# A change to a kernel

A Trainium2 kernel in raw Bass. Each change is traced through the code before it is run; then its result is given, and at the end why.

## The inputs

From the reference program:

~~~python
kernel_name = 'mk_adj_ffn_d1_adj_r2_10da6a'
_drawn_inputs = setup_inputs
def setup_inputs(seed: int=0):
    np.random.seed(seed)
    _w = jnp.asarray
    def _rec_inputs():
        import jax
        import jax.numpy as jnp
        _gk = jax.random.key(seed)
        x = -0.0002928 + 1 * jax.random.normal(jax.random.fold_in(_gk, 1), (128, 64, 128), jnp.float32)
        _a = jax.random.bernoulli(jax.random.fold_in(_gk, 2), 0.125, (64, 64))
        _a = jnp.logical_or(_a, jnp.swapaxes(_a, -1, -2))
        _a = jnp.logical_or(_a, jnp.eye(64, dtype=bool))
        adj = _a.astype(jnp.int32)
        return (x, adj)
    x, adj = _rec_inputs()
    def _L0_gnn_setup():
        import jax, jax.numpy as jnp
        import numpy as np
        ALPHA = 0.2
        key = jax.random.key(seed)
        k1, k2, k3, k4 = jax.random.split(key, 4)
        B, N, Din, Dout = (8, 1024, 128, 128)
        h = jax.random.normal(k1, (B, N, Din), dtype=jnp.float32)
        adj = jax.random.randint(k2, (N, N), 0, 2, dtype=jnp.int32)
        w_bound = float(np.sqrt(6.0 / (Din + Dout)))
        a_bound = float(np.sqrt(6.0 / (2 * Dout + 1)))
        W = jax.random.uniform(k3, (Din, Dout), dtype=jnp.float32, minval=-w_bound, maxval=w_bound)
        a = jax.random.uniform(k4, (2 * Dout, 1), dtype=jnp.float32, minval=-a_bound, maxval=a_bound)
        return {'h': h, 'adj': adj, 'W': W, 'a': a}
    _L0_gnn_all = _L0_gnn_setup()
    _L0_gnn_in = {k: v for k, v in _L0_gnn_all.items() if k in ('W', 'a')}
    del _L0_gnn_all
    def _L0_ffn_setup():
        import jax, jax.numpy as jnp
        import numpy as np
        B, S, D, H, E, K = (8, 4096, 128, 512, 8, 2)
        key = jax.random.key(seed)
        ks = jax.random.split(key, 7)
        s_in = 1.0 / np.sqrt(D)
        s_hid = 1.0 / np.sqrt(H)
        return {'x': jax.random.normal(ks[0], (B, S, D), dtype=jnp.float32), 'Wg': jax.random.uniform(ks[1], (E, D), jnp.float32, -s_in, s_in), 'bg': jax.random.uniform(ks[2], (E,), jnp.float32, -s_in, s_in), 'W1': jax.random.uniform(ks[3], (E, H, D), jnp.float32, -s_in, s_in), 'b1': jax.random.uniform(ks[4], (E, H), jnp.float32, -s_in, s_in), 'W2': jax.random.uniform(ks[5], (E, D, H), jnp.float32, -s_hid, s_hid), 'b2': jax.random.uniform(ks[6], (E, D), jnp.float32, -s_hid, s_hid)}
    _L0_ffn_all = _L0_ffn_setup()
    _L0_ffn_in = {k: v for k, v in _L0_ffn_all.items() if k in ('Wg', 'bg', 'W1', 'b1', 'W2', 'b2')}
    del _L0_ffn_all
    return {'x': x, 'adj': adj, 'L0_gnn_W': _L0_gnn_in['W'], 'L0_gnn_a': _L0_gnn_in['a'], 'L0_ffn_Wg': _L0_ffn_in['Wg'], 'L0_ffn_bg': _L0_ffn_in['bg'], 'L0_ffn_W1': _L0_ffn_in['W1'], 'L0_ffn_b1': _L0_ffn_in['b1'], 'L0_ffn_W2': _L0_ffn_in['W2'], 'L0_ffn_b2': _L0_ffn_in['b2']}
def setup_inputs(seed=0):
    import zlib
    import numpy as np
    out = dict(_drawn_inputs(seed))
    spreads = {}
    factors = {'L0_ffn_b1': 4.006, 'L0_ffn_b2': 3.186}
    for name, (base, spread) in spreads.items():
        noise = np.random.default_rng([zlib.crc32(name.encode()), seed]).standard_normal(out[name].shape)
        drawn = base * np.exp(spread * noise) if base else spread * noise
        out[name] = jnp.asarray(drawn.astype(out[name].dtype))
    for name, factor in factors.items():
        out[name] = (out[name] * factor).astype(out[name].dtype)
    return out
~~~

## The kernel

This version passes the check below. Parts that the changes do not touch are left out, as marked.

~~~python
import concourse.bass as bass
from concourse import mybir
from contextlib import ExitStack
F32 = mybir.dt.float32
F32R = mybir.dt.float32r
BF16 = mybir.dt.bfloat16
I32 = mybir.dt.int32
U32 = mybir.dt.uint32
ALU = mybir.AluOpType
ACT = mybir.ActivationFunctionType
AX = mybir.AxisListType.X
P = 128
NODES = 64
TOKENS = 128 * NODES
D = 128
H = 512
E = 8
SUB = 4
GROUP = SUB * P
GROUPS = TOKENS // GROUP
HC = H // P
WEIGHT, ID = D, D + 1
ROW = D + 2
CAP = TOKENS + GROUP
EPS = 1e-5
SLOPE = 0.2
BATCHES = [slice(0, 1), slice(1, 4), slice(4, 8), slice(8, 12), slice(12, GROUPS)]
BATCH = 4
FULL = TOKENS // GROUP
BUFS = 4
QUADS = 7
STAGES = 5
MASKED = -1e30
META = 4
FIRST = 1
C_IDENT = 0
C_BEFORE = C_IDENT + P
C_EXPERT = C_BEFORE + P
C_BASE = C_EXPERT + 2 * SUB * E
C_TOKEN = C_BASE + SUB * E
C_PAD = C_TOKEN + 2 * SUB
C_FULL = C_PAD + SUB
C_END = C_FULL + FULL
def shape_constants(np):
    c = np.zeros((P, C_END), np.float32)
    c[:, C_IDENT:C_IDENT + P] = np.eye(P)
    c[:, C_BEFORE:C_BEFORE + P] = np.triu(np.ones((P, P)), 1)
    c[:, C_EXPERT:C_BASE] = np.tile(np.arange(E), 2 * SUB)
    c[:, C_BASE:C_TOKEN] = np.tile(np.arange(E) * CAP, SUB)
    for k in range(2):
        c[:, C_TOKEN + k * SUB:C_TOKEN + (k + 1) * SUB] = (np.arange(SUB)[None, :] * P + np.arange(P)[:, None]
                                                           + k * TOKENS - GROUP)
    c[:, C_PAD:C_FULL] = 2 * TOKENS + np.arange(P)[:, None] * SUB + np.arange(SUB)[None, :]
    c[:, C_FULL:C_END] = GROUP * (np.arange(FULL) + 1)
    return c
def gnn_moe_kernel(nc, x, adj, w, wt, a, wg_t, bg, w1_t, b1_t, w2_t, b2_t, consts, out):
    ctx = ExitStack()
    with ctx:
        def sb(name, shape, dt=F32):
            return ctx.enter_context(nc.sbuf_tensor(name, shape, dt))
        def sem(name):
            return ctx.enter_context(nc.semaphore(name))
        slots = nc.dram_tensor("expert_slots", [E * CAP, ROW], F32, kind="Internal").ap()
        moe_rows = nc.dram_tensor("moe_rows", [2 * TOKENS + GROUP, D], F32, kind="Internal").ap()
        moe_groups = moe_rows[0:2 * TOKENS, :].rearrange("(k g s p) d -> k g p s d", k=2, s=SUB, p=P)
        x_groups = x.rearrange("(g s p) d -> g p s d", s=SUB, p=P)
        out_groups = out.rearrange("(g s p) d -> g p s d", s=SUB, p=P)
        cst = sb("cst", [P, C_END])
        ident = cst[:, C_IDENT:C_IDENT + P]
        expert_no = cst[:, C_EXPERT:C_BASE].rearrange("p (k s e) -> p k s e", k=2, s=SUB)
        ident_b = sb("ident_b", [P, P], BF16)
        before_b = sb("before_b", [P, P], BF16)
        ones_b = sb("ones_b", [P, P], BF16)
        minus_half = sb("minus_half", [P, BATCH, SUB])
        act_scratch = sb("act_scratch", [P, 1])
        pool_scratch = sb("pool_scratch", [P, 1])
        w_sb = sb("w_sb", [P, D])
# ... lines 78 to 80 left out
        w_a = sb("w_a", [P, 2, P])
        adj_i = sb("adj_i", [P, P], I32)
        mask_b = sb("mask_b", [P, SUB, P], BF16)
        wg_sb = sb("wg_sb", [P, E])
        bg_sb = sb("bg_sb", [P, E])
        b1_sb = sb("b1_sb", [P, E, HC])
        b2_sb = sb("b2_sb", [P, E])
        w1_raw = sb("w1_raw", [P, E, H])
        w2_raw = sb("w2_raw", [P, E, HC, D])
        w1_hi = sb("w1_hi", [P, E, H], F32R)
        w1_lo = sb("w1_lo", [P, E, H], F32R)
        w2_hi = sb("w2_hi", [P, E, HC, D], F32R)
        w2_lo = sb("w2_lo", [P, E, HC, D], F32R)
        pad_rows = sb("pad_rows", [P, SUB, ROW])
        x_all = sb("x_all", [P, GROUPS, SUB, D])
# ... lines 96 to 117 left out
        u = sb("u", [P, SUB, D])
        xr = sb("xr", [P, SUB, D])
        xn2 = [sb(f"xn2_{q}", [P, SUB, D]) for q in range(2)]
        rows = [sb(f"rows{q}", [P, 2, SUB, ROW]) for q in range(2)]
        xn2_t = sb("xn2_t", [P, GROUP])
        logit = sb("logit", [P, SUB, E])
        top = sb("top", [P, SUB, 8])
        top_i = sb("top_i", [P, SUB, 8], U32)
        gap = sb("gap", [P, SUB])
        gap_e = sb("gap_e", [P, SUB])
        gap_1 = sb("gap_1", [P, SUB])
        top_f = sb("top_f", [P, 2, SUB])
        chosen = sb("chosen", [P, 2, SUB, E])
        chosen_b = sb("chosen_b", [P, SUB, E], BF16)
        base = sb("base", [P, SUB, E])
        rank = sb("rank", [P, SUB, E])
        slot_p = sb("slot_p", [P, 2, SUB, E])
        slot_i = [sb(f"slot_i{q}", [P, 2 * SUB], I32) for q in range(2)]
        token_f = sb("token_f", [P, 2, SUB])
        count_f = sb("count_f", [P, GROUPS + 1, E])
        count_i = sb("count_i", [P, E], I32)
        blocks_f = sb("blocks_f", [P, E])
        blocks_i = sb("blocks_i", [P, E], I32)
        blocks_r = sb("blocks_r", [P, E])
        blocks_m = sb("blocks_m", [P, E])
        ones8 = sb("ones8", [P, E])
        until_f = sb("until_f", [P, E])
        until_i = sb("until_i", [P, E + 2], I32)
        pairs_f = sb("pairs_f", [P, 1])
        short = sb("short", [P, FULL, 2, GROUPS // 2])
        due_f = sb("due_f", [P, FULL, 2])
        due_i = sb("due_i", [P, FULL, 2], I32)
        xs = sb("xs", [P, SUB, ROW])
        xh = sb("xh", [P, GROUP], F32R)
        xl = sb("xl", [P, GROUP], F32R)
        meta = sb("meta", [P, META, SUB, 2])
        hr = [v[:, :, :].rearrange("p s d -> p (s d)") for v in (z, score, prob, prob_t)]
        hh = sb("hh", [P, HC, GROUP], F32R)
        hl = sb("hl", [P, HC, GROUP], F32R)
        yb = sb("yb", [P, GROUP])
        ys = [hrelu, hexp, u, xr]
        ysi = [sb(f"ysi{b}", [P, SUB], I32) for b in range(BUFS)]
        def moe_in(k, g):
            raw, high = ((w1_raw, w1_hi), (w2_raw, w2_hi))[k]
            part = raw[:, g, :] if g < E else high[:, g - E, :].bitcast(F32)
            return part if k == 0 else part.rearrange("p c d -> p (c d)")
        bank = [ctx.enter_context(nc.psum_tensor(f"bank{n}", [P, 512], F32)) for n in range(8)]
        ps_t1, ps_z, ps_wh, ps_tp, ps_av, ps_t3, ps_route, ps_setup = bank
        ps_gate, ps_rank, ps_count = ps_route[:, 0:SUB * E], ps_setup[:, 0:SUB * E], ps_setup[:, 64:64 + E]
        ps_h = bank[0:4]
        ps_x, ps_y, ps_yt = bank[4:7]
        c_w = sem("c_w")
        c_wt = sem("c_wt")
        c_a = sem("c_a")
        c_adj0 = sem("c_adj0")
        c_adj1 = sem("c_adj1")
        c_cst = sem("c_cst")
        c_wg = sem("c_wg")
# ... lines 176 to 218 left out
        x2_ok = sem("x2_ok")
        xn2_ok = sem("xn2_ok")
        xn2_ps = sem("xn2_ps")
        xn2_t_ok = sem("xn2_t_ok")
        gate_ps = sem("gate_ps")
        logit_ok = sem("logit_ok")
        top_ok = sem("top_ok")
        topi_ok = sem("topi_ok")
        gap_ok = sem("gap_ok")
        gape_ok = sem("gape_ok")
        gap1_ok = sem("gap1_ok")
        topf_ok = sem("topf_ok")
        p1_ok = sem("p1_ok")
        p2_ok = sem("p2_ok")
        chosen_ok = sem("chosen_ok")
        chosenb_ok = sem("chosenb_ok")
        rowid_ok = sem("rowid_ok")
        rowx_ok = sem("rowx_ok")
        rowp_ok = sem("rowp_ok")
        rank_ps = sem("rank_ps")
        rank_ok = sem("rank_ok")
        met = sem("met")
        slotp_ok = sem("slotp_ok")
        token_ok = sem("token_ok")
        slot_ok = sem("slot_ok")
        base_ok = sem("base_ok")
        count_ok = sem("count_ok")
        blocks_ok = sem("blocks_ok")
        table_ok = sem("table_ok")
        pads_out = sem("pads_out")
# ... lines 249 to 251 left out
        xl_ok = sem("xl_ok")
        meta_ok = sem("meta_ok")
        h_ps = sem("h_ps")
        r_ok = sem("r_ok")
        hh_even_ok = sem("hh_even_ok")
        hh_odd_ok = sem("hh_odd_ok")
        hl_ok = sem("hl_ok")
        y_ps = sem("y_ps")
        yb_ok = sem("yb_ok")
        yt_ps = sem("yt_ps")
        ys_ok = sem("ys_ok")
        stood = sem("stood")
        sum_ok = sem("sum_ok")
        final_ok = sem("final_ok")
        out_ok = sem("out_ok")
        due_met = sem("due_met")
        moe_got = [sem(f"moe_got{g}") for g in range(GROUPS)]
        x_in, rows_out = ([sem(f"{n}{q}") for q in range(2)] for n in ("x_in", "rows_out"))
        scattered = [sem(f"scattered{b}") for b in range(BUFS)]
        def tiles(ap):
            return ap[:, :].rearrange("p (t j) -> p t j", t=SUB)
        def later(n):
            return not isinstance(n, int) or n > 0
        def by_steps(eng, step):
            def at(t):
                step(t, [t - n if 0 <= t - n < GROUPS else None for n in range(STAGES)], t % 2, t // 2)
            for t in range(6):
                at(t)
            with eng.Fori(3, GROUPS // 2) as m:
                for q in range(2):
                    step(2 * m + q, [2 * m + (q - n) for n in range(STAGES)], q, m)
            for t in range(GROUPS, GROUPS + STAGES - 1):
                at(t)
        def block_bounds(eng):
            eng.wait_ge(table_ok, 1)
            return [0] + [eng.value_load(until_i[0:1, e:e + 1], min_val=1, max_val=TOKENS * 2 // GROUP + E)
                          for e in range(E)]
        def pairs_and_rest(eng):
            eng.wait_ge(table_ok, 1)
            return [eng.value_load(until_i[0:1, E + n:E + n + 1], min_val=1, max_val=most) for n, most in ((0, E), (1, 2))]
        def all_sent(eng, pairs, rest):
            for b in range(2):
                eng.wait_ge(scattered[b], pairs * (16 * SUB) + 16 * SUB * QUADS)
            eng.wait_ge(scattered[2], rest * (16 * SUB) + 16 * SUB * QUADS)
            eng.wait_ge(scattered[3], 16 * SUB * (QUADS + 1))
        block = ctx.enter_context(nc.Block())
        @block.sync
        def _(sp):
            sp.dma_start(a_sb[:, :], a).then_inc(c_a, 16)
            sp.dma_start(cst[:, :], consts).then_inc(c_cst, 16)
            sp.dma_start(x_all[:, 0, :, :], x_groups[0]).then_inc(x_in[0], 16)
            sp.dma_start(wt_sb[:, :], wt).then_inc(c_wt, 16)
            sp.wait_ge(int_zeros, 1)
            sp.dma_start(adj_i[0:NODES, 0:NODES], adj).then_inc(c_adj0, 16)
            sp.dma_start(adj_i[NODES:P, NODES:P], adj).then_inc(c_adj1, 16)
            sp.dma_start(w_sb[:, :], w).then_inc(c_w, 16)
            sp.dma_start(x_all[:, 1, :, :], x_groups[1]).then_inc(x_in[1], 16)
            sp.dma_start(wg_sb[:, :], wg_t).then_inc(c_wg, 16)
            sp.dma_start(bg_sb[:, :], bg.partition_broadcast(P)).then_inc(c_bg, 16)
            with sp.Fori(1, GROUPS // 2) as m:
                for q in range(2):
                    sp.wait_ge(x_in[q], 16 * m)
                    sp.dma_start(x_all[:, bass.ds(2 * m + q, 1), :, :],
                                 x_groups[bass.ds(2 * m + q, 1)].rearrange("g p s d -> p g s d")).then_inc(x_in[q], 16)
            sp.dma_start(w1_raw[:, :, :], w1_t).then_inc(c_w1, 16)
            sp.dma_start(w2_raw[:, :, :, :], w2_t).then_inc(c_w2, 16)
            sp.dma_start(b1_sb[:, :, :], b1_t).then_inc(c_b1, 16)
            sp.dma_start(b2_sb[:, :], b2_t).then_inc(c_b2, 16)
            def pass_on(m, q):
                g = 2 * m + q
                xn2_due, sent, passed = [v if isinstance(v, int) else nc.snap(v) for v in
                                         (SUB * g + SUB, 16 * 2 * SUB * m, 32 * g)]
                sp.wait_ge(xn2_ok, xn2_due)
                if later(m):
                    sp.wait_ge(rows_out[q], sent)
                if later(g):
                    sp.wait_ge(rowx_ok, passed)
                for k in range(2):
                    sp.dma_start(rows[q][:, k, :, 0:D], xn2[q][:, :, :]).then_inc(rowx_ok, 16)
            for q in range(2):
                pass_on(0, q)
# ... lines 333 to 343 left out
            def load_block(first_row, i):
                sp.wait_ge(xs_ps, i + FIRST)
                sp.wait_ge(meta_ok, i + FIRST)
                sp.dma_start(xs[:, :, :], slots[bass.ds(first_row, GROUP), :].rearrange("(p s) r -> p s r", s=SUB)
                             ).then_inc(xs_in, 16)
            with sp.Fori(0, bounds[1]) as i:
                own = nc.s_assert_within(i, 0, FULL - 1, skip_runtime_bounds_check_because="an expert has at most TOKENS tokens")
                for q in range(2):
                    due = sp.value_load(due_i[0:1, bass.ds(own, 1), q], min_val=16 * 2 * SUB, max_val=16 * 2 * SUB * (GROUPS // 2))
                    sp.wait_ge(rows_out[q], due)
                    sp.sem_inc(due_met, 1)
                load_block(own * GROUP, i)
            for q in range(2):
                sp.wait_ge(rows_out[q], 16 * 2 * SUB * (GROUPS // 2))
            for e in range(1, E):
                with sp.Fori(bounds[e], bounds[e + 1]) as i:
                    row = nc.s_assert_within((i - bounds[e]) * GROUP + e * CAP, e * CAP, (e + 1) * CAP - GROUP,
                                             skip_runtime_bounds_check_because="an expert has at most TOKENS tokens")
                    load_block(row, i)
            load_block(0, bounds[E])
            pairs, rest = pairs_and_rest(sp)
            all_sent(sp, pairs, rest)
            for g in range(GROUPS):
                for k in range(2):
                    sp.dma_start(moe_in(k, g).rearrange("p (s d) -> p s d", s=SUB), moe_groups[k, g]).then_inc(moe_got[g], 16)
            for g in range(GROUPS):
                sp.wait_ge(final_ok, g + 1)
                sp.dma_start(out_groups[g], x_all[:, g, :, :]).then_inc(out_ok, 16)
            sp.wait_ge(out_ok, 16 * GROUPS)
        @block.gpsimd
        def _(pool):
            nc.gpsimd.memset(adj_i[:, :], 0).then_inc(int_zeros, 1)
            nc.gpsimd.memset(minus_half[:, :, :], -0.5)
            nc.gpsimd.memset(pad_rows[:, :, :], 0.0).then_inc(row_zeros, 1)
            pool.wait_ge(c_cst, 16)
            pool.wait_ge(row_zeros, 1)
            nc.gpsimd.tensor_copy(pad_rows[:, :, ID].bitcast(I32), cst[:, C_PAD:C_FULL]).then_inc(pads_ok, 1)
            def first_rstd(b):
                n = BATCHES[b].stop - BATCHES[b].start
                pool.wait_ge(var1_ok, b + 1)
                nc.gpsimd.tensor_tensor(rstd1[:, BATCHES[b], :], var1[:, BATCHES[b], :], minus_half[:, 0:n, :], ALU.pow
                                        ).then_inc(rstd1_ok, 1)
            def step(t, groups, q, m):
                _, _, gx, _, gr = groups
                if isinstance(t, int) and t == 0:
                    first_rstd(0)
                if gx is not None:
                    pool.wait_ge(var2_ok, gx + 1)
                    if later(gx):
                        pool.wait_ge(xn2_ok, SUB * gx)
                    nc.gpsimd.tensor_tensor(rstd2[:, :], var2[:, :], minus_half[:, 0, :], ALU.pow).then_inc(rstd2_ok, 1)
                if isinstance(t, int) and t + 1 < len(BATCHES):
                    first_rstd(t + 1)
                if gr is not None:
                    pool.wait_ge(slot_ok, gr + 1)
                    pool.wait_ge(rowx_ok, 32 * (gr + 1))
                    pool.sem_inc(stood, 1)
                    for k in range(2):
                        for j in range(SUB):
                            nc.gpsimd.indirect_dma_start(
                                out=slots, out_offset=bass.IndirectOffsetOnAxis(
                                    ap=slot_i[q][:, k * SUB + j:k * SUB + j + 1], axis=0),
                                in_=rows[q][:, k, j, :], in_offset=None).then_inc(rows_out[q], 16)
            by_steps(pool, step)
            pairs, rest = pairs_and_rest(pool)
            def send_rows(i, b):
                pool.wait_ge(ys_ok, i + (FIRST + 2))
                pool.sem_inc(stood, 1)
                for t in range(SUB):
                    nc.gpsimd.indirect_dma_start(
                        out=moe_rows, out_offset=bass.IndirectOffsetOnAxis(ap=ysi[b][:, t:t + 1], axis=0),
                        in_=ys[b][:, t, :], in_offset=None).then_inc(scattered[b], 16)
            with pool.Fori(0, QUADS) as m:
                for b in range(BUFS):
                    send_rows(BUFS * m + b, b)
            with pool.Fori(0, pairs) as n:
                for b in range(2):
                    send_rows(2 * n + (BUFS * QUADS + b), b)
            with pool.Fori(0, rest) as r:
                send_rows(2 * pairs + r + BUFS * QUADS, 2)
            send_rows(2 * pairs + rest + BUFS * QUADS, 3)
            all_sent(pool, pairs, rest)
        @block.scalar
        def _(act):
            act.wait_ge(c_cst, 16)
            nc.scalar.copy(act_scratch[:, :], cst[:, 0:1]).then_inc(yb_ok, FIRST)
            def high_halves(e):
                act.wait_ge(c_w1, 16)
                act.wait_ge(c_w2, 16)
                nc.scalar.copy(w1_hi[:, bass.ds(e, 1), :].rearrange("p e h -> p (e h)"),
                               w1_raw[:, bass.ds(e, 1), :].rearrange("p e h -> p (e h)"))
                nc.scalar.copy(w2_hi[:, bass.ds(e, 1), :, :].rearrange("p e c d -> p (e c d)"),
                               w2_raw[:, bass.ds(e, 1), :, :].rearrange("p e c d -> p (e c d)")).then_inc(hi_ok, 1)
            act.wait_ge(wa_ps, 1)
            nc.scalar.copy(w_a[:, :, :], ps_setup[:, 0:2 * P].rearrange("p (k j) -> p k j", k=2)).then_inc(wa_ok, 1)
            def step(t, groups, q, m):
# ... lines 440 to 457 left out
                if gl is not None:
                    act.wait_ge(gap_ok, gl + 1)
                    nc.scalar.activation(gap_e[:, :], gap[:, :], ACT.Exp).then_inc(gape_ok, 1)
                if g1 is not None:
# ... lines 462 to 500 left out
            def round_x(i):
                act.wait_ge(xs_ps, i + FIRST + 1)
                nc.scalar.copy(xh[:, :], ps_x[:, :]).then_inc(xh_ok, 1)
# ... lines 504 to 518 left out
        def _(dve):
# ... lines 520 to 527 left out
            nc.vector.tensor_copy(token_f[:, :, :], cst[:, C_TOKEN:C_PAD].rearrange("p (k s) -> p k s", k=2))
            nc.vector.tensor_copy(base[:, :, :], cst[:, C_BASE:C_TOKEN].rearrange("p (t e) -> p t e", t=SUB)).then_inc(base_ok, 1)
            dve.wait_ge(start_ok, 1)
            nc.vector.tensor_copy(meta[:, META - 1, :, 1].bitcast(I32), cst[:, C_PAD:C_FULL])
# ... lines 532 to 540 left out
            def first_stats(b):
                for g in range(BATCHES[b].start, BATCHES[b].stop):
                    dve.wait_ge(x_in[g % 2], 16 * (g // 2 + 1))
                    for j in range(SUB):
                        last = nc.vector.bn_stats(bn1[:, g - BATCHES[b].start, j, :], x_all[:, g, j, :])
                last.then_inc(stats1_ok, 1)
                dve.wait_ge(stats1_ok, b + 1)
                for g in range(BATCHES[b].start, BATCHES[b].stop):
                    for j in range(SUB):
                        last = nc.vector.bn_aggr(mv1[:, g, j, :], bn1[:, g - BATCHES[b].start, j, :])
                last.then_inc(aggr1_ok, 1)
                dve.wait_ge(aggr1_ok, b + 1)
                nc.vector.tensor_scalar(var1[:, BATCHES[b], :], mv1[:, BATCHES[b], :, 1], EPS, None, ALU.add).then_inc(var1_ok, 1)
            def step(t, groups, q, m):
                g0, g1, gx, gl, gr = groups
                if isinstance(t, int) and t == 0:
                    first_stats(0)
                if gr is not None:
                    dve.wait_ge(rank_ps, gr + 1)
                    dve.wait_ge(base_ok, gr + 1)
                    nc.vector.tensor_tensor(rank[:, :, :], ps_rank.rearrange("p (t e) -> p t e", t=SUB),
                                            base[:, :, :], ALU.add).then_inc(rank_ok, 1)
                    nc.vector.tensor_tensor(count_f[:, bass.ds(gr + 1, 1), :].rearrange("p g e -> p (g e)"), ps_count,
                                            count_f[:, bass.ds(gr, 1), :].rearrange("p g e -> p (g e)"), ALU.add
# ... lines 565 to 579 left out
                if gx is not None:
                    dve.wait_ge(hexp_ok, gx + 1)
                    nc.vector.tensor_scalar(u[:, :, :], hexp[:, :, :], 1.0, -1.0, ALU.min, ALU.add).then_inc(u_ok, 1)
                if gx is not None:
                    dve.wait_ge(u_ok, gx + 1)
                    nc.vector.tensor_tensor(x_all[:, bass.ds(gx, 1), :, :].rearrange("p g s d -> p (g s) d"),
                                            xr[:, :, :], u[:, :, :], ALU.add).then_inc(x2_ok, 1)
                if gr is not None:
                    dve.wait_ge(slotp_ok, gr + 1)
                    if later(m - 2):
                        dve.wait_ge(rows_out[q], 16 * 2 * SUB * (m - 2))
                    with nc.allow_low_precision(reason="one term of a sum is a slot's number, the others are zero"):
                        nc.vector.tensor_reduce(slot_i[q][:, :], slot_p[:, :, :, :].rearrange("p k t e -> p (k t) e"),
                                                AX, ALU.add).then_inc(slot_ok, 1)
                if gx is not None:
                    dve.wait_ge(x2_ok, gx + 1)
# ... lines 596 to 599 left out
                if g1 is not None:
                    dve.wait_ge(score_ok, g1 + 1)
                    nc.vector.tensor_reduce(smax[:, :], score[:, :, :], AX, ALU.max).then_inc(max_ok, 1)
                for j in range(SUB):
                    if gx is not None:
# ... lines 605 to 607 left out
                    if j == 0 and g1 is not None:
                        dve.wait_ge(max_ok, g1 + 1)
                        nc.vector.tensor_scalar(neg_max[:, :], smax[:, :], -1.0, None, ALU.mult).then_inc(neg_ok, 1)
                if gx is not None:
                    dve.wait_ge(stats2_ok, gx + 1)
                if gl is not None:
                    if later(gl):
                        dve.wait_ge(rowid_ok, gl)
                        dve.wait_ge(token_ok, gl)
                    nc.vector.tensor_scalar(token_f[:, :, :], token_f[:, :, :], float(GROUP), None, ALU.add).then_inc(token_ok, 1)
                if gx is not None:
                    for j in range(SUB):
                        last = nc.vector.bn_aggr(mv2[:, j, :], bn2[:, j, :])
                    last.then_inc(aggr2_ok, 1)
                if gx is not None:
                    dve.wait_ge(aggr2_ok, gx + 1)
                    nc.vector.tensor_scalar(var2[:, :], mv2[:, :, 1], EPS, None, ALU.add).then_inc(var2_ok, 1)
                if g0 is not None:
                    if not later(t - 6):
# ... lines 627 to 629 left out
                    for j in range(SUB):
                        nc.vector.tensor_scalar(xn1[:, j, :], x_all[:, bass.ds(g0, 1), j, :].rearrange("p g d -> p (g d)"),
                                                mv1[:, bass.ds(g0, 1), j, 0], rstd1[:, bass.ds(g0, 1), j],
                                                ALU.subtract, ALU.mult
                                                ).then_inc(xn1_ok, 1)
                if gl is not None:
                    if not later(gl):
                        dve.wait_ge(c_bg, 16)
                    dve.wait_ge(gate_ps, gl + 1)
                    nc.vector.tensor_tensor(logit[:, :, :], ps_gate.rearrange("p (t e) -> p t e", t=SUB),
                                            bg_sb[:, None, :].to_broadcast([P, SUB, E]), ALU.add).then_inc(logit_ok, 1)
                    dve.wait_ge(logit_ok, gl + 1)
                    dve.sem_inc(met, 1)
                    for j in range(SUB):
                        last = nc.vector.max(top[:, j, :], logit[:, j, :])
                    last.then_inc(top_ok, 1)
                    dve.wait_ge(top_ok, gl + 1)
                    nc.vector.tensor_tensor(gap[:, :], top[:, :, 1], top[:, :, 0], ALU.subtract).then_inc(gap_ok, 1)
                    for j in range(SUB):
                        last = nc.vector.max_index(top_i[:, j, :], top[:, j, :], logit[:, j, :])
                    last.then_inc(topi_ok, 1)
                    dve.wait_ge(topi_ok, gl + 1)
                    nc.vector.tensor_copy(top_f[:, :, :], top_i[:, :, 0:2].rearrange("p t k -> p k t")).then_inc(topf_ok, 1)
                    dve.wait_ge(topf_ok, gl + 1)
                    nc.vector.tensor_tensor(chosen[:, :, :, :], expert_no,
                                            top_f[:, :, :, None].to_broadcast([P, 2, SUB, E]), ALU.is_equal
                                            ).then_inc(chosen_ok, 1)
                if g1 is not None:
                    dve.wait_ge(exp_ok, SUB * g1 + SUB)
                    if later(g1):
                        dve.wait_ge(hexp_ok, g1)
                    nc.vector.reciprocal(inv_sum[:, :], psum_row[:, :]).then_inc(inv_ok, 1)
                if gl is not None:
                    dve.wait_ge(chosen_ok, gl + 1)
                    if later(gl):
                        dve.wait_ge(rank_ps, gl)
                    nc.vector.tensor_tensor(chosen_b[:, :, :], chosen[:, 0, :, :], chosen[:, 1, :, :], ALU.add
                                            ).then_inc(chosenb_ok, 1)
                if gx is not None:
                    dve.wait_ge(rstd2_ok, gx + 1)
                    if later(gx):
                        dve.wait_ge(xn2_ok, SUB * gx)
                    nc.vector.scalar_tensor_tensor(shift[:, :], mv2[:, :, 0], -1.0, rstd2[:, :], ALU.mult, ALU.mult
                                                   ).then_inc(shift_ok, 1)
                if gl is not None:
                    dve.wait_ge(gape_ok, gl + 1)
                    nc.vector.tensor_scalar(gap_1[:, :], gap_e[:, :], 1.0, None, ALU.add).then_inc(gap1_ok, 1)
                if gl is not None:
                    if later(m + (q - 2)):
                        dve.wait_ge(rows_out[1 - q], 16 * 2 * SUB * (m + (q - 2)))
                    dve.wait_ge(gap1_ok, gl + 1)
                    nc.vector.reciprocal(rows[1 - q][:, 0, :, WEIGHT], gap_1[:, :]).then_inc(p1_ok, 1)
                    dve.wait_ge(p1_ok, gl + 1)
                    nc.vector.tensor_tensor(rows[1 - q][:, 1, :, WEIGHT], gap_e[:, :], rows[1 - q][:, 0, :, WEIGHT], ALU.mult
                                            ).then_inc(p2_ok, 1)
                    dve.wait_ge(token_ok, gl + 1)
                    nc.vector.tensor_copy(rows[1 - q][:, :, :, ID].bitcast(I32), token_f[:, :, :]
                                          ).then_inc(rowid_ok, 1)
                if isinstance(t, int) and t + 1 < len(BATCHES):
                    first_stats(t + 1)
                if not isinstance(t, int) and q == 1:
                    low_halves(m - 3)
                if isinstance(t, int) and GROUPS < t < GROUPS + 4:
                    low_halves(t - GROUPS + 4)
            def low_halves(e):
                dve.wait_ge(hi_ok, e + 1)
                for lo, raw, hi in ((w1_lo[:, bass.ds(e, 1), :], w1_raw[:, bass.ds(e, 1), :], w1_hi[:, bass.ds(e, 1), :]),
                                    (w2_lo[:, bass.ds(e, 1), :, :], w2_raw[:, bass.ds(e, 1), :, :],
                                     w2_hi[:, bass.ds(e, 1), :, :])):
                    flat = "p e h -> p (e h)" if raw is not None and len(raw.shape) == 3 else "p e c d -> p (e c d)"
                    last = nc.vector.tensor_tensor(lo.rearrange(flat), raw.rearrange(flat), hi.rearrange(flat).bitcast(F32),
                                                   ALU.subtract)
                last.then_inc(lo_ok, 1)
            by_steps(dve, step)
            dve.wait_ge(count_ok, GROUPS)
            nc.vector.tensor_copy(count_i[:, :], count_f[:, GROUPS, :])
            nc.vector.tensor_scalar(blocks_f[:, :], count_f[:, GROUPS, :], float(GROUP - 1), 1.0 / GROUP, ALU.add, ALU.mult
                                    ).then_inc(blocks_ok, 1)
            dve.wait_ge(blocks_ok, 1)
            nc.vector.tensor_scalar(blocks_i[:, :], blocks_f[:, :], 0.5 - 0.5 / GROUP, None, ALU.subtract).then_inc(blocks_ok, 1)
            dve.wait_ge(blocks_ok, 2)
            nc.vector.tensor_copy(blocks_r[:, :], blocks_i[:, :]).then_inc(blocks_ok, 1)
            dve.wait_ge(blocks_ok, 3)
            nc.vector.tensor_scalar(blocks_m[:, :], blocks_r[:, :], 1.0, None, ALU.max).then_inc(blocks_ok, 1)
            dve.wait_ge(blocks_ok, 4)
            nc.vector.tensor_tensor_scan(until_f[:, :], ones8[:, :], blocks_m[:, :], 0.0, ALU.mult, ALU.add).then_inc(blocks_ok, 1)
            dve.wait_ge(blocks_ok, 5)
            nc.vector.tensor_copy(until_i[:, 0:E], until_f[:, :])
            nc.vector.tensor_scalar(until_i[:, E:E + 1], until_f[:, E - 1:E], 0.5, 0.75 - FULL, ALU.mult, ALU.add
                                    ).then_inc(blocks_ok, 1)
            dve.wait_ge(blocks_ok, 6)
            nc.vector.tensor_copy(pairs_f[:, :], until_i[:, E:E + 1]).then_inc(blocks_ok, 1)
            nc.vector.tensor_tensor(short[:, :, :, :], cst[:, C_FULL:C_END][:, :, None, None].to_broadcast([P, FULL, 2, GROUPS // 2]),
                                    count_f[:, 0:GROUPS, 0].rearrange("p (m q) -> p q m", q=2)[:, None, :, :]
                                    .to_broadcast([P, FULL, 2, GROUPS // 2]), ALU.is_gt).then_inc(blocks_ok, 1)
            dve.wait_ge(blocks_ok, 7)
            nc.vector.scalar_tensor_tensor(blocks_f[:, 0:1], pairs_f[:, :], -2.0, until_f[:, E - 1:E], ALU.mult, ALU.add
                                           ).then_inc(blocks_ok, 1)
            dve.wait_ge(blocks_ok, 8)
            nc.vector.tensor_reduce(due_f[:, :, :], short[:, :, :, :], AX, ALU.add).then_inc(blocks_ok, 1)
            dve.wait_ge(blocks_ok, 9)
            nc.vector.tensor_scalar(until_i[:, E + 1:E + 2], blocks_f[:, 0:1], float(BUFS * QUADS + 1), None, ALU.subtract)
            dve.wait_ge(blocks_ok, 10)
            nc.vector.tensor_scalar(due_i[:, :, :], due_f[:, :, :], 16.0 * 2 * SUB, 16.0 * 2 * SUB, ALU.mult, ALU.max
                                    ).then_inc(table_ok, 1)
            pairs, rest = pairs_and_rest(dve)
            def low_x(i):
                dve.wait_ge(xh_ok, i + 1)
                nc.vector.tensor_tensor(xl[:, :], ps_x[:, :], xh[:, :].bitcast(F32), ALU.subtract).then_inc(xl_ok, 1)
            def keep_meta(i):
                dve.wait_ge(xs_in, 16 * (i + 1))
                nc.vector.tensor_copy(meta[:, bass.ds(i & (META - 1), 1), :, :].rearrange("p n t k -> p (n t) k"),
                                      xs[:, :, WEIGHT:ROW]).then_inc(meta_ok, 1)
            def weigh(i, b, sent):
                kept = (i + META) & (META - 1)
                dve.wait_ge(meta_ok, i + FIRST + 1)
                dve.wait_ge(yt_ps, i + 2)
                if later(sent):
                    dve.wait_ge(scattered[b], sent * (16 * SUB))
                nc.vector.tensor_tensor(ys[b][:, :, :], tiles(ps_yt), meta[:, bass.ds(kept, 1), :, 0].rearrange("p n t -> p (n t)")
                                        [:, :, None].to_broadcast([P, SUB, D]), ALU.mult)
                nc.vector.tensor_copy(ysi[b][:, :], meta[:, bass.ds(kept, 1), :, 1].rearrange("p n t -> p (n t)").bitcast(I32)
                                      ).then_inc(ys_ok, 1)
            def halve_hidden(i):
                dve.wait_ge(ys_ok, i + FIRST)
                for c in range(HC):
# ... lines 756 to 760 left out
                    if c % 2 == 0:
                        dve.wait_ge(hh_even_ok, HC // 2 * i + (c // 2 + 1))
                    else:
                        dve.wait_ge(hh_odd_ok, HC // 2 * i + (c // 2 + 1))
                    nc.vector.tensor_tensor(hl[:, c, :], hr[c], hh[:, c, :].bitcast(F32), ALU.subtract
                                            ).then_inc(hl_ok, 1)
                low_x(i + 1)
            def turn(i, b, sent):
                halve_hidden(i + 1)
                weigh(i, b, sent)
            keep_meta(0)
            low_x(0)
            halve_hidden(0)
            for b in range(BUFS):
                turn(b, b, 0)
            with dve.Fori(1, QUADS) as m:
                for b in range(BUFS):
                    turn(BUFS * m + b, b, m)
            with dve.Fori(0, pairs) as n:
                for b in range(2):
                    turn(2 * n + (BUFS * QUADS + b), b, n + QUADS)
            with dve.Fori(0, rest) as r:
                turn(2 * pairs + r + BUFS * QUADS, 2, r + QUADS)
            weigh(2 * pairs + rest + BUFS * QUADS, 3, QUADS)
            for g in range(GROUPS):
                dve.wait_ge(moe_got[g], 32)
                x2 = x_all[:, g, :, :].rearrange("p s d -> p (s d)")
                nc.vector.tensor_tensor(x2, x2, moe_in(0, g), ALU.add).then_inc(sum_ok, 1)
                dve.wait_ge(sum_ok, g + 1)
                nc.vector.tensor_tensor(x2, x2, moe_in(1, g), ALU.add).then_inc(final_ok, 1)
        @block.tensor
        def _(pe):
            pe.wait_ge(c_cst, 16)
            pe.wait_ge(c_wt, 16)
            pe.wait_ge(a_rep_ok, 1)
            nc.tensor.matmul(ps_setup[:, 0:P], wt_sb[:, :], a_rep[:, 0, :], start=True, stop=True).then_inc(xs_ps, FIRST)
            nc.tensor.matmul(ps_setup[:, P:2 * P], wt_sb[:, :], a_rep[:, 1, :], start=True, stop=True).then_inc(wa_ps, 1)
            def step(t, groups, q, m):
                g0, g1, gx, gl, _ = groups
                if g1 is not None:
                    if later(g1):
                        pe.wait_ge(prob_t_ok, g1)
                    for j in range(SUB):
# ... lines 804 to 806 left out
                if g0 is not None:
                    if later(g0):
                        pe.wait_ge(xn1_t_ok, g0)
                    for j in range(SUB):
# ... lines 811 to 821 left out
                if gl is not None:
                    pe.wait_ge(chosenb_ok, gl + 1)
                    if later(gl):
                        pe.wait_ge(count_ok, gl)
                    nc.tensor.matmul(ps_rank, before_b[:, :], chosen_b[:, :, :], start=True, stop=False)
                    for j in range(SUB - 1):
# ... lines 828 to 873 left out
            def transpose_x(i):
                pe.wait_ge(xs_in, 16 * (i + 1))
                for t in range(SUB):
                    last = nc.tensor.transpose(ps_x[:, t * P:(t + 1) * P], xs[:, t, 0:D], ident)
                last.then_inc(xs_ps, 1)
            def transpose_y(i):
                pe.wait_ge(yb_ok, i + (FIRST + 1))
                pe.wait_ge(ys_ok, i + (1 + FIRST))
                for t in range(SUB):
                    last = nc.tensor.transpose(ps_yt[:, t * D:(t + 1) * D], yb[:, t * P:(t + 1) * P], ident)
                last.then_inc(yt_ps, 1)
# ... lines 885 to 910 left out
def kernel(x, adj, L0_gnn_W, L0_gnn_a, L0_ffn_Wg, L0_ffn_bg, L0_ffn_W1, L0_ffn_b1, L0_ffn_W2, L0_ffn_b2):
# ... lines 912 to 914 left out
    def laid(v):
        return np.ascontiguousarray(v)
# ... lines 917 to 932 left out
    aps = {n: nc.dram_tensor(n, v.shape, mybir.dt.from_np(v.dtype), kind="ExternalInput").ap() for n, v in arrays.items()}
    out = nc.dram_tensor("out", (TOKENS, D), F32, kind="ExternalOutput").ap()
# ... lines 935 to 938 left out
~~~

## The check

Each version is built for the chip and then run in the instruction-level simulator with its race detector on. The run must end, and the outputs must be finite and agree with the reference within bounds. A version can fail by a data race, a semaphore race, a deadlock, NaN or inf, wrong values, a read of memory that it has not written, or a refusal by the build. The simulator fills memory that was never written with NaN and refuses most reads of bytes that still belong to an earlier tile.

## Change 1, to the kernel above

~~~diff
--- before.py
+++ after.py
@@ -48,7 +48,7 @@
     c[:, C_EXPERT:C_BASE] = np.tile(np.arange(E), 2 * SUB)
     c[:, C_BASE:C_TOKEN] = np.tile(np.arange(E) * CAP, SUB)
     for k in range(2):
-        c[:, C_TOKEN + k * SUB:C_TOKEN + (k + 1) * SUB] = (np.arange(SUB)[None, :] * P + np.arange(P)[:, None]
+        c[:, C_TOKEN + k * SUB:C_TOKEN + (k + 1) * SUB] = (np.arange(P)[:, None] * SUB + np.arange(SUB)[None, :]
                                                            + k * TOKENS - GROUP)
     c[:, C_PAD:C_FULL] = 2 * TOKENS + np.arange(P)[:, None] * SUB + np.arange(SUB)[None, :]
     c[:, C_FULL:C_END] = GROUP * (np.arange(FULL) + 1)
@@ -62,7 +62,7 @@
             return ctx.enter_context(nc.semaphore(name))
         slots = nc.dram_tensor("expert_slots", [E * CAP, ROW], F32, kind="Internal").ap()
         moe_rows = nc.dram_tensor("moe_rows", [2 * TOKENS + GROUP, D], F32, kind="Internal").ap()
-        moe_groups = moe_rows[0:2 * TOKENS, :].rearrange("(k g s p) d -> k g p s d", k=2, s=SUB, p=P)
+        moe_groups = moe_rows[0:2 * TOKENS, :].rearrange("(k g p s) d -> k g p (s d)", k=2, s=SUB, p=P)
         x_groups = x.rearrange("(g s p) d -> g p s d", s=SUB, p=P)
         out_groups = out.rearrange("(g s p) d -> g p s d", s=SUB, p=P)
         cst = sb("cst", [P, C_END])
@@ -127,6 +127,7 @@
         gap_e = sb("gap_e", [P, SUB])
         gap_1 = sb("gap_1", [P, SUB])
         top_f = sb("top_f", [P, 2, SUB])
+        above = sb("above", [P, SUB])
         chosen = sb("chosen", [P, 2, SUB, E])
         chosen_b = sb("chosen_b", [P, SUB, E], BF16)
         base = sb("base", [P, SUB, E])
@@ -142,7 +143,8 @@
         blocks_m = sb("blocks_m", [P, E])
         ones8 = sb("ones8", [P, E])
         until_f = sb("until_f", [P, E])
-        until_i = sb("until_i", [P, E + 2], I32)
+        until_i = sb("until_i", [P, E + 3], I32)
+        low_f = sb("low_f", [P, 1])
         pairs_f = sb("pairs_f", [P, 1])
         short = sb("short", [P, FULL, 2, GROUPS // 2])
         due_f = sb("due_f", [P, FULL, 2])
@@ -228,6 +230,7 @@
         gape_ok = sem("gape_ok")
         gap1_ok = sem("gap1_ok")
         topf_ok = sem("topf_ok")
+        above_ok = sem("above_ok")
         p1_ok = sem("p1_ok")
         p2_ok = sem("p2_ok")
         chosen_ok = sem("chosen_ok")
@@ -265,7 +268,7 @@
         final_ok = sem("final_ok")
         out_ok = sem("out_ok")
         due_met = sem("due_met")
-        moe_got = [sem(f"moe_got{g}") for g in range(GROUPS)]
+        moe_got, moe_got1 = ([sem(f"{n}{g}") for g in range(GROUPS)] for n in ("moe_got", "moe_got1_"))
         x_in, rows_out = ([sem(f"{n}{q}") for q in range(2)] for n in ("x_in", "rows_out"))
         scattered = [sem(f"scattered{b}") for b in range(BUFS)]
         def tiles(ap):
@@ -362,10 +365,18 @@
                     load_block(row, i)
             load_block(0, bounds[E])
             pairs, rest = pairs_and_rest(sp)
+            below_last = sp.value_load(until_i[0:1, E + 2:E + 3], min_val=16 * SUB * QUADS, max_val=16 * SUB * (QUADS + 2))
+            for b in range(2):
+                sp.wait_ge(scattered[b], pairs * (16 * SUB) + 16 * SUB * QUADS)
+            sp.wait_ge(scattered[2], below_last)
+            sp.wait_ge(scattered[3], 16 * SUB * QUADS)
+            sp.sem_inc(due_met, 1)
+            for g in range(GROUPS):
+                sp.dma_start(moe_in(0, g), moe_groups[0, g]).then_inc(moe_got[g], 16)
             all_sent(sp, pairs, rest)
+            sp.sem_inc(due_met, 1)
             for g in range(GROUPS):
-                for k in range(2):
-                    sp.dma_start(moe_in(k, g).rearrange("p (s d) -> p s d", s=SUB), moe_groups[k, g]).then_inc(moe_got[g], 16)
+                sp.dma_start(moe_in(1, g), moe_groups[1, g]).then_inc(moe_got1[g], 16)
             for g in range(GROUPS):
                 sp.wait_ge(final_ok, g + 1)
                 sp.dma_start(out_groups[g], x_all[:, g, :, :]).then_inc(out_ok, 16)
@@ -654,6 +665,9 @@
                     nc.vector.tensor_tensor(chosen[:, :, :, :], expert_no,
                                             top_f[:, :, :, None].to_broadcast([P, 2, SUB, E]), ALU.is_equal
                                             ).then_inc(chosen_ok, 1)
+                    if later(gl):
+                        dve.wait_ge(rowid_ok, gl)
+                    nc.vector.tensor_tensor(above[:, :], top_f[:, 0, :], top_f[:, 1, :], ALU.is_gt).then_inc(above_ok, 1)
                 if g1 is not None:
                     dve.wait_ge(exp_ok, SUB * g1 + SUB)
                     if later(g1):
@@ -683,8 +697,11 @@
                     nc.vector.tensor_tensor(rows[1 - q][:, 1, :, WEIGHT], gap_e[:, :], rows[1 - q][:, 0, :, WEIGHT], ALU.mult
                                             ).then_inc(p2_ok, 1)
                     dve.wait_ge(token_ok, gl + 1)
-                    nc.vector.tensor_copy(rows[1 - q][:, :, :, ID].bitcast(I32), token_f[:, :, :]
-                                          ).then_inc(rowid_ok, 1)
+                    dve.wait_ge(above_ok, gl + 1)
+                    nc.vector.scalar_tensor_tensor(rows[1 - q][:, 0, :, ID].bitcast(I32), above[:, :], float(TOKENS), token_f[:, 0, :],
+                                                   ALU.mult, ALU.add)
+                    nc.vector.scalar_tensor_tensor(rows[1 - q][:, 1, :, ID].bitcast(I32), above[:, :], -float(TOKENS), token_f[:, 1, :],
+                                                   ALU.mult, ALU.add).then_inc(rowid_ok, 1)
                 if isinstance(t, int) and t + 1 < len(BATCHES):
                     first_stats(t + 1)
                 if not isinstance(t, int) and q == 1:
@@ -725,11 +742,16 @@
             dve.wait_ge(blocks_ok, 7)
             nc.vector.scalar_tensor_tensor(blocks_f[:, 0:1], pairs_f[:, :], -2.0, until_f[:, E - 1:E], ALU.mult, ALU.add
                                            ).then_inc(blocks_ok, 1)
-            dve.wait_ge(blocks_ok, 8)
+            nc.vector.scalar_tensor_tensor(low_f[:, :], pairs_f[:, :], -2.0, until_f[:, E - 2:E - 1], ALU.mult, ALU.add
+                                           ).then_inc(blocks_ok, 1)
+            dve.wait_ge(blocks_ok, 9)
             nc.vector.tensor_reduce(due_f[:, :, :], short[:, :, :, :], AX, ALU.add).then_inc(blocks_ok, 1)
-            dve.wait_ge(blocks_ok, 9)
+            dve.wait_ge(blocks_ok, 10)
+            nc.vector.tensor_scalar(low_f[:, :], low_f[:, :], float(QUADS - BUFS * QUADS), float(QUADS), ALU.add, ALU.max
+                                    ).then_inc(blocks_ok, 1)
             nc.vector.tensor_scalar(until_i[:, E + 1:E + 2], blocks_f[:, 0:1], float(BUFS * QUADS + 1), None, ALU.subtract)
-            dve.wait_ge(blocks_ok, 10)
+            dve.wait_ge(blocks_ok, 12)
+            nc.vector.tensor_scalar(until_i[:, E + 2:E + 3], low_f[:, :], 16.0 * SUB, None, ALU.mult)
             nc.vector.tensor_scalar(due_i[:, :, :], due_f[:, :, :], 16.0 * 2 * SUB, 16.0 * 2 * SUB, ALU.mult, ALU.max
                                     ).then_inc(table_ok, 1)
             pairs, rest = pairs_and_rest(dve)
@@ -783,10 +805,13 @@
                 turn(2 * pairs + r + BUFS * QUADS, 2, r + QUADS)
             weigh(2 * pairs + rest + BUFS * QUADS, 3, QUADS)
             for g in range(GROUPS):
-                dve.wait_ge(moe_got[g], 32)
+                dve.wait_ge(moe_got[g], 16)
                 x2 = x_all[:, g, :, :].rearrange("p s d -> p (s d)")
                 nc.vector.tensor_tensor(x2, x2, moe_in(0, g), ALU.add).then_inc(sum_ok, 1)
+            for g in range(GROUPS):
+                dve.wait_ge(moe_got1[g], 16)
                 dve.wait_ge(sum_ok, g + 1)
+                x2 = x_all[:, g, :, :].rearrange("p s d -> p (s d)")
                 nc.vector.tensor_tensor(x2, x2, moe_in(1, g), ALU.add).then_inc(final_ok, 1)
         @block.tensor
         def _(pe):
~~~

### Trace

1. The hunks in order.
- Token constant: the id in a group becomes `p * SUB + s`.
- `moe_groups`: read back as `(k g p s) d -> k g p (s d)`.
- New SBUF: `above` [P,4], `low_f` [P,1]; `until_i` grows to E+3 columns.
- New semaphores: `above_ok` and sixteen `moe_got1_g`.
- SP tail: loads `below_last`, makes four partial waits on `scattered`, issues the plane-0 gathers into `moe_in(0, g)`, then `all_sent`, then plane 1. Two more `due_met` increments.
- DVE step: `above = top0 > top1`; row ids move by plus or minus TOKENS.
- DVE table: `low_f`, column E+2, `blocks_ok` counts 9, 10, 12.
- DVE tail: two loops, on `moe_got` and `moe_got1`.

2. Layout. Partition p, sub s, group g now has id g·512 + 4p + s. The new view gives partition p the rows 4p..4p+3 as 512 contiguous values, in the (s d) order of `x2`. `moe_in` is [P,512] in both planes, so the shapes agree.

3. Ids. Row 0 gets tok + above·8192, row 1 gets 8192 + tok − above·8192. Plane 0 therefore holds the lower-numbered expert's result, and never one of expert 7. Values stay below 16384, exact in fp32. The Trainium skill (PSUM) restricts VectorE write dtypes in PSUM, but `rows` is SBUF; the int32 output is a plain converted write. Operands are SBUF from partition 0.

4. Hazards on `above`. Its read of `top_f` follows `wait_ge(topf_ok, gl + 1)`. Its readers follow `wait_ge(above_ok, gl + 1)`. Its next write follows `wait_ge(rowid_ok, gl)`. The next write of `top_f` lies after the previous step's wait on `above_ok`. The first id write carries no increment; the second, behind it in the same queue, raises `rowid_ok`, as before once per group.

5. `blocks_ok`. Counts: blocks_f 1, blocks_i 2, blocks_r 3, blocks_m 4, scan 5, pairs column 6, pairs_f 7, short 8. In the passing code blocks_f gave 9, the reduce 10, matching the old last wait of 10. Now blocks_f 9, low_f 10, reduce 11, second low_f 12. The wait of 9 covers `short` (8); 10 covers the first `low_f` and blocks_f; 12 covers `due_f` and `low_f`. The write of column E+2 precedes the `table_ok` instruction, as columns 0..E+1 do. No wait is left unmeetable.

6. Semaphores: 17 more. The printed names come to about 76, lines 176 to 218 hold at most 43, so about 140 against the 256 on the core, of which some are reserved.

7. Block numbering. `weigh(i)` waits `yt_ps >= i + 2` and `meta_ok >= i + 2`, and reads slot `i & 3`. With N = until[7], `pairs` = round(N/2 − 15.25) and `rest` = N − 2·pairs − 29. N=36: pairs 3, rest 1, last index 6+1+28 = 35. N=37: pairs 3, rest 2, last index 36. So sends run 0..N−1, one per block. `send_rows(i)` waits `ys_ok >= i + 3`; the initial counts are in lines left out. With 16384 rows, N is between 32 and 39.

8. Which sends do the early waits cover? `scattered[0]`, `[1]` are awaited in full, so all their quad and pair sends, indices up to 27+2·pairs. `scattered[3] >= 448` covers its seven quad sends; the eighth is index N−1, an expert-7 block. For buffer 2, below_last = 64·max(U − 2·pairs − 21, 7), with U = until[6]. The rest blocks have indices 28+2·pairs+r, and those below U number U − 28 − 2·pairs. Adding 7 gives U − 2·pairs − 21, which matches. U ≤ N−1 keeps it within 7+rest, inside the `value_load` bounds. With N=36, expert 7 of about 4 blocks, U=32: low = 5, raised to 7, below_last 448. Every row of plane 0 is then sent before the gather. Is 448 ambiguous? Send 8 on buffer 2 follows `weigh`'s `wait_ge(scattered[b], sent * 64)` through `ys_ok`, so its increments come only after 448 is reached. Buffer 3 has the same guard with `QUADS`. The semaphore question closes.

9. DRAM overlap. The remaining sends write plane 1 (8192..16383) or, for pad rows, 16384 upward. The gather reads rows 0..8191. The indices are disjoint. Stale or unfilled slots depend on the pad writes in lines 333 to 343, left out. The Trainium skill does not say whether a detector takes `out=moe_rows` by index or as the whole tensor; in the second case the unordered scatter would show as a race.

10. SBUF destination of the early gather. `moe_in(0, g)` is `w1_raw[:, g, :]` for g < 8 and `w1_hi[:, g - E, :]` for g ≥ 8. So g=15 overwrites `w1_hi[:, 7, :]`, the weights of expert 7. Are the first-layer matmuls of the last expert-7 block done by then? The matmul lines (885 to 910) and part of `halve_hidden` are left out; the printed chain is followed. Case rest=1, N=36: the SP waits cover send 33 (buffer 1). That send follows `weigh(33)`, which is in `turn(33)` after `halve_hidden(34)`. That function waits `hh_even_ok`/`hh_odd_ok` for block 34, so the first layer of block 34 is done. Block 35 is the open one: `halve_hidden(35)` comes in `turn(34)`, whose send is on buffer 2 as rest r=0, index 34 ≥ U, not awaited.

11. Does another SP wait cover block 35? `load_block(0, bounds[E])` waits `xs_ps >= 37` and `meta_ok >= 37`: with the initial 1, transposes of x for blocks 0..35. A transpose of block 35 precedes its first-layer matmuls, which need `xh` and `xl`; it does not cover them. `weigh(33)` also waits `yt_ps >= 35`. `transpose_y(i)` waits `ys_ok >= i + 2` and `yb_ok >= i + 2`, and the offsets suggest one priming transpose, so 35 is block 33's own transpose. Where it stands against block 35's matmuls is unseen. `low_x(35)` runs at the end of `halve_hidden(34)`, just before `weigh(33)`, so block 35's matmuls can begin about then. If PE issues them ahead of block 33's `transpose_y`, in-order matmul completion (the Trainium skill, TensorE) orders them; but `halve_hidden(35)` waiting `ys_ok` and the shared banks `ps_h`, read for block 34 up to then, leave both orders possible. The printed lines give no edge.

12. Case rest=2, N=37: the last covered send is still 33, after `halve_hidden(34)`. Block 36 is open. Block 36 needs `low_x(36)`, which DVE issues in `halve_hidden(35)`, after `weigh(33)`. Its first-layer matmuls therefore cannot be ordered before send 33 under any PE order. With expert 7 holding three or more blocks, below_last stays 448, and the DMA write to `w1_hi[:, 7, :]` is unordered against those reads.

13. The rest. `w1_raw` was last read by `low_halves`, earlier on DVE than every `weigh`. Plane 1 into `w2_raw`/`w2_hi` stays behind `all_sent`. The DVE tail waits 16 per semaphore, one DMA each, and `sum_ok >= g + 1` before the second add.

14. Weighing. Layout, ids and counts close. The early gather overwrites `w1_hi` of expert 7 with no wait that follows the last block's matmuls: certain for odd N, and not closed by a printed line for even N. The overlap on `moe_rows` is a lesser possibility of the same kind. Wrong values would follow only if the DMA lands first, whereas the missing order holds on every schedule. A data race is expected.

Verdict before the run: it fails with a data race (chance of passing: 24 in 100).

### Result

The version failed with a data race.

~~~text
RaceCondition: Single-core race (core 0)
WRITE(w1_hi) without proper synchronization with prior op READ(w1_hi) which is PE instruction #1737, but this WRITE is only synchronized with PE instructions through #1722. The current op is SDMA packets on HWDGE queue of SP (qSPDynamicHW) engines 0,1,2,3,4,5,6,7,8,9,10,11,12,13,14,15 (#120 on engine 0).
Prior Instruction I-4875 :  PE Matmult wait:S[xl_ok]>=R[PE_tmp_4869] out=[dt.float32@bank0_set:[[512, 128], [1, 512]]] in=[dt.float32r@xl_set:[[512, 128], [1, 512]], dt.float32r@w1_hi_set+3584:[[4096, 128], [1, 128]]] start_tensor_calc=False stop_tensor_calc=True tile_size=(128, 128) tile_position=(0, 0)  update:S[h_ps]++1
Current Instruction I-625 :  SP DMACopy out=[dt.float32@w1_hi_set+3584:[[4096, 128], [1, 512]]] in=[dt.float32@moe_rows_set+983040:[[512, 128], [1, 512]]] queue=qSPDynamicHW mode=Copy oob_is_err=True cce_op=AluOpType.bypass single_packet=False ant_dge_precooked=True  update:S[moe_got15]+=16
~~~

## Trying a fix

Steps 10 to 12 found this. PE #1737 reads `w1_hi` at 3584, expert 7; SP, synchronized through #1722, overwrites it by the `moe_got15` gather from plane 0. That gather must follow `all_sent`, which covers the last block's send; groups 0 to 14 use storage already free.

~~~diff
--- before.py
+++ after.py
@@ -372,8 +372,9 @@
             sp.wait_ge(scattered[3], 16 * SUB * QUADS)
             sp.sem_inc(due_met, 1)
-            for g in range(GROUPS):
+            for g in range(GROUPS - 1):
                 sp.dma_start(moe_in(0, g), moe_groups[0, g]).then_inc(moe_got[g], 16)
             all_sent(sp, pairs, rest)
             sp.sem_inc(due_met, 1)
+            sp.dma_start(moe_in(0, GROUPS - 1), moe_groups[0, GROUPS - 1]).then_inc(moe_got[GROUPS - 1], 16)
             for g in range(GROUPS):
                 sp.dma_start(moe_in(1, g), moe_groups[1, g]).then_inc(moe_got1[g], 16)
~~~

The last send follows its block's matmuls through `yt_ps` and `ys_ok`, so `all_sent` orders them before the moved write. Each `moe_got` still reaches 16, and no memory is added. The remaining risk is a later scatter on `moe_rows` against the early gathers, which the first error may have hidden; its rows are disjoint, and unordered scatters over other rows already pass in the base kernel. Passing is likely. Chance of passing: 84 in 100.

The patched version passed the check.

The run confirms that group 15 was the exposed plane-0 gather and that the other early gathers pass; the patched version was not run on a chip. The patch cures the fault. It gives up the early fetch of one group of sixteen. An SP wait on `h_ps` after the last block's first layer would likely serve too. The forecast's path from those matmuls to `yt_ps` rests partly on left-out PE lines.

## Why change 1 failed

The Trainium skill, Trainium Architecture — The Big Picture, says that engines synchronize only through semaphores, so an overwrite of what another engine reads needs a wait that follows the last reader. Before the change `all_sent` stood ahead of both planes' gathers and gave that order.

A chip is exposed too (not run): the DMA can replace weights that PE still reads.

The trace in hindsight. Step 10 decided it: it names the g = 15 overwrite of expert 7's weights.

Two statements are false. Step 1, "four partial waits": at most two are partial, as `scattered[0]` and `scattered[1]` are awaited in full, which step 8 states. Step 14, "certain for odd N": step 12 shows it only for three or more blocks of expert 7; with one block at N = 37, the wait covers send 35, after `halve_hidden(36)`.

Steps 7, 9 and 11 rested on left-out lines, and step 11 guessed the priming transpose. The message does not give N. The patched version keeps the early read of `moe_rows` for groups 0 to 14, so the doubt of step 9 is settled for the simulator only.

To carry over. When a DMA is moved ahead of a full barrier such as `all_sent`, check that the remaining waits cover the last reader of its reused destination buffer as well as the writers of its source.
